# A change to a kernel

A Trainium2 kernel in raw Bass. Each change is traced through the code before it is run; then its result is given, and at the end why.

## The inputs

The reference program's inputs, by name, type and shape:

~~~text
x: float32 [2, 1024, 256]
ctx_1024: float32 [2, 77, 256]
mask_Bx1xSxS2_bk1: bool [2, 1, 1024, 77]
mask_Bx1xSxS2_ik1: int32 [2, 1, 1024, 77]
mask_BxSxS2_ik1: int32 [2, 1024, 77]
mask_BxS2_bf1: bool [2, 77]
L0_xattn_Wq: float32 [256, 256]
L0_xattn_bq: float32 [256]
L0_xattn_Wk: float32 [256, 256]
L0_xattn_bk: float32 [256]
L0_xattn_Wv: float32 [256, 256]
L0_xattn_bv: float32 [256]
L0_xattn_Wo: float32 [256, 256]
L0_xattn_bo: float32 [256]
L0_ffn_gate_w: float32 [8, 256]
L0_ffn_gate_b: float32 [8]
L0_ffn_expert_w: float32 [8, 256, 256]
L0_ffn_expert_b: float32 [8, 256]
L1_xattn_wq: float32 [256, 256]
L1_xattn_wk: float32 [256, 256]
L1_xattn_wv: float32 [256, 256]
L1_xattn_wo: float32 [256, 256]
L1_xattn_bo: float32 [256]
L1_ffn_rhs: float32 [256, 256]
L2_xattn_gamma: float32 [256]
L2_xattn_beta: float32 [256]
L2_ffn_gate_weight: float32 [8, 256]
L2_ffn_e_score_correction_bias: float32 [8]
L2_ffn_gate_proj: float32 [8, 128, 256]
L2_ffn_up_proj: float32 [8, 128, 256]
L2_ffn_down_proj: float32 [8, 256, 128]
L3_xattn_Wq: float32 [256, 1024]
L3_xattn_Wk: float32 [256, 256]
L3_xattn_Wv: float32 [256, 256]
L3_xattn_Wo: float32 [1024, 256]
L3_xattn_rel_pos_bias: float32 [16, 768]
L3_ffn_router_w: float32 [256, 8]
L3_ffn_router_b: float32 [8]
L3_ffn_w1: float32 [8, 256, 1024]
L3_ffn_b1: float32 [8, 1024]
L3_ffn_w2: float32 [8, 1024, 256]
L3_ffn_b2: float32 [8, 256]
L3_ffn_ow1: float32 [256, 1024]
L3_ffn_ob1: float32 [1024]
L3_ffn_ow2: float32 [1024, 256]
L3_ffn_ob2: float32 [256]
~~~

## The kernel

This version passes the check below. Parts that the changes do not touch are left out, as marked.

~~~python
import numpy as np
import concourse.bass as bass
from concourse import mybir
from contextlib import ExitStack
F32 = mybir.dt.float32
F32R = mybir.dt.float32r
BF16 = mybir.dt.bfloat16
I32 = mybir.dt.int32
U8 = mybir.dt.uint8
ALU = mybir.AluOpType
ACT = mybir.ActivationFunctionType
AX = mybir.AxisListType
P = 128
NT = 16
TB = 8
D = 256
CL = 77
HC = 8 * CL
QC = 4 * CL
NEG = -float(2 ** 50)
MAGIC = 12582912.0
NJ = 23
CAP = 320
OVER = 2048 - CAP
NS3 = 8 * CAP + OVER
BLK0 = [0, 1, 3, 4, 6]
BLKN = [2, 3, 2, 3, 2]
C_IDX = 0
C_THR = 8
C_TRI = 16
C_END = 80
C_E320 = 264
C_KIND = 272
C_VIND = 276
C_IDX4 = 531
C_ALL = 535
class Lane:
    def __init__(self, sem, clock):
        self.sem, self.n, self.prog, self.seen = sem, 0, [], {}
        self.t, self.at, self.clock = 0.0, 0.0, clock
    def wait(self, *toks):
        for k in toks:
            if k is None:
                continue
            if isinstance(k, list):
                self.wait(*k)
                continue
            sem, v, t = k
            self.at = max(self.at, t)
            if self.seen.get(sem, 0) < v:
                self.seen[sem] = v
                self.prog.append((0, sem, v))
    def put(self, cost, fn, sem, inc):
        start = max(self.t, self.at)
        self.t = start + cost
        self.at = 0.0
        self.prog.append((1, fn, sem, inc))
        self.clock["emitted"] += 1
        self.clock["last"] = self.t
        return self.t
    def quiet(self, cost, fn):
        self.put(cost, fn, None, 0)
    def do(self, cost, fn, late=120.0):
        t = self.put(cost, fn, self.sem, 1)
        self.n += 1
        self.clock["last"] = t + late
        return (self.sem, self.n, t + late)
    def play(self, eng):
        for kind, a, *b in self.prog:
            if kind == 0:
                eng.wait_ge(a, b[0])
            else:
                i = a(eng)
                if b[0] is not None:
                    i.then_inc(b[0], b[1])
class Ring:
    def __init__(self, n):
        self.q = [(i, []) for i in range(n)]
    def get(self):
        while not self.q:
            yield
        return self.q.pop(0)
    def free(self, i, *toks):
        self.q.append((i, list(toks)))
    def after(self, *toks):
        self.q = [(i, t + list(toks)) for i, t in self.q]
def bc(ap, dims):
    return bass.AP(tensor=ap.tensor, offset=ap.offset, ap=[list(ap.ap[0])] + [list(d) for d in dims])
def build_model(nc, I, out, last=8):
    ctx = ExitStack()
    with ctx:
        def sb(name, shape, dt=F32):
            return ctx.enter_context(nc.sbuf_tensor("s_" + name, shape, dt))
        def sem(name):
            return ctx.enter_context(nc.semaphore("q_" + name))
        clock = {"emitted": 0, "last": 0.0}
        PE, AC, DV, PO, SP = (Lane(sem(n), clock) for n in ("pe", "act", "dve", "pool", "sp"))
        ps = ctx.enter_context(nc.psum_tensor("ps", [P, 8, 512], F32))
        X = sb("X", [P, NT, D])
        XN = sb("XN", [P, NT, D])
        XNT = sb("XNT", [P, 2, 2, 512])
        QT = sb("QT", [P, 2, 2, 512])
        PB = sb("PB", [P, 3, 640])
        PT = sb("PT", [P, 2, 640])
        ATT = sb("ATT", [P, 2, D])
        OT = sb("OT", [P, 2, 2, 128])
        R1 = sb("R1", [P, 8600])
        R2 = sb("R2", [P, 6144])
        R3 = sb("R3", [P, 2560])
        R4 = sb("R4", [P, 2048])
        CT = sb("CT", [P, 2, 2, CL])
        CTS = sb("CTS", [P, 2, 2, CL])
        CN = sb("CN", [P, 2, D + 1])
        CST = sb("CST", [P, C_ALL])
        ROPE = sb("ROPE", [P, TB, 2, 64])
        IDN = sb("IDN", [P, P])
        SELF = sb("SELF", [P, 640])
        VAUG = sb("VAUG", [P, 2, 16, 17])
        KT = sb("KT", [P, 2, CL])
        ONE1 = sb("ONE1", [1, P])
        XS = sb("XS", [P, 2, D])
        XST = sb("XST", [P, 2, 2, 128])
        YB = sb("YB", [P, 3, D])
        GA = sb("GA", [P, 4, D])
        HB = sb("HB", [P, 2, 2, 128])
        HT = sb("HT", [P, 2, 128])
        LG = sb("LG", [P, 2, 8, 8])
        RT = sb("RT", [P, 2, 12, 64])
        RV = sb("RV", [P, 2, 24, 8])
        SLOT = sb("SLOT", [P, 2, 2, 8], I32)
        EIDF = sb("EIDF", [P, 2, 24])
        EID = sb("EID", [P, 2, 24], I32)
        ST = sb("ST", [P, 4, 24])
        SM = sb("SM", [P, 4, 32])
        SMI = sb("SMI", [P, 4, 4], I32)
        MX = sb("MX", [P, 4, 8])
        REC = sb("REC", [P, 4, 8])
        ONES = sb("ONES", [33, P], F32R)
        BR = sb("BR", [33, 2816], F32R)
        MKR = sb("MKR", [97, 4096], BF16)
        MK = MKR[0:CL, :].rearrange("p (l n) -> p l n", l=2)
        MROW = MKR[96:97, 0:2 * QC].rearrange("p (b n) -> p b n", b=2)
        ZROW = MKR[96:97, 1024:1160]
        SELB = sb("SELB", [CL, QC], BF16)
        UB = sb("UB", [P, P], BF16)
        OB = sb("OB", [P, P], BF16)
        MB = sb("MB", [P, 2, 84], BF16)
        RSQ = sb("RSQ", [P, 2, 256], BF16)
        RSC = sb("RSC", [P, 256])
        LSC = sb("LSC", [P, 2, 4, 4])
        GB = sb("GB", [P, 32])
        GBET = sb("GBET", [P, 2, D])
        QB = sb("QB", [P, 2])
        KB = sb("KB", [P, 2])
        GW = sb("GW", [P, 3, 2, 8])
        B1 = sb("B1", [P, 9, 8])
        xs_d = [nc.dram_tensor(f"xs{b}", [NJ * P, D], F32, kind="Internal").ap() for b in range(2)]
        ys_d = [nc.dram_tensor(f"ys{b}", [NJ * P, D], F32, kind="Internal").ap() for b in range(2)]
        xs3_d = nc.dram_tensor("xs3", [NS3, D], F32, kind="Internal").ap()
        ys3_d = nc.dram_tensor("ys3", [NS3, D], F32, kind="Internal").ap()
        def cst(col, dims, parts=P):
            return bc(CST[0:parts, col:col + 1], dims)
        T = {}
        counts = {}
        dsem = {}
        def dma(lane, key, o, i, cost=650.0, late=2500.0, **kw):
            if key not in dsem:
                dsem[key] = sem("d_" + key)
            counts[key] = counts.get(key, 0) + 16
            t = lane.put(cost, lambda e: e.dma_start(o, i, **kw), dsem[key], 16)
            return (dsem[key], counts[key], t + late)
        def need(*key):
            key = key if len(key) > 1 else key[0]
            while key not in T:
                yield
            return T[key]
        tok = None
        for g in range(4):
            T["x", 0, g] = dma(SP, f"x{g}", X[:, 4 * g:4 * g + 4, :], I["x"][4 * g:4 * g + 4].rearrange("t p d -> p t d"))
            if g == 0:
                dma(SP, "cst", CST[:, :], I["cst"])
                dma(SP, "cst", IDN[:, :], I["idn"])
                dma(SP, "cst", SELF[0:CL, :], I["sel"])
                dma(SP, "cst", CT[:, 0, :, :], I["ctxT"][0].rearrange("(k p) c -> p k c", p=P))
                dma(SP, "cst", CT[:, 1, :, :], I["ctxT"][1].rearrange("(k p) c -> p k c", p=P))
        W0 = R1[:, 0:2048].rearrange("p (w k n) -> p w k n", w=4, k=2)
        W1 = R1[:, 2048:4096].rearrange("p (w k n) -> p w k n", w=4, k=2)
        KX = [R1[:, 4096 + 2252 * l:4096 + 2252 * l + 1232].rearrange("p (b h n) -> p b h n", b=2, h=2) for l in range(2)]
        VX = [R1[:, 4096 + 2252 * l + 1232:4096 + 2252 * (l + 1)].rearrange("p (b h k n) -> p b h k n", b=2, h=2, k=5) for l in range(2)]
        WQ3 = R1[:, 0:2048].rearrange("p (k n) -> p k n", k=2)
        VWO = R1[:, 2048:7168].rearrange("p (b h k n) -> p b h k n", b=2, h=2, k=5)
        KBD = R1[:, 7168:8400].rearrange("p (b g n) -> p b g n", b=2, g=4)
        EW = R2[:, 0:4096].rearrange("p (k e n) -> p k e n", k=2, e=8)
        GU = R2[:, 0:4096].rearrange("p (k e n) -> p k e n", k=2, e=8)
        DN = R2[:, 4096:6144].rearrange("p (e n) -> p e n", e=8)
        VTF = R3[:, 0:2560].rearrange("p (o h n) -> p o h n", o=2, h=2)
        RB = R3[:, 0:2464].rearrange("p (s n) -> p s n", s=2)
        WO3 = R4[:, 0:2048].rearrange("p (r n) -> p r n", r=8)
        QRT = R4[:, 0:2048].rearrange("p (s n) -> p s n", s=4)
        WK3 = QT[:, 0, 0, :].rearrange("p (k n) -> p k n", k=2)
        WV3 = QT[:, 0, 1, :].rearrange("p (k n) -> p k n", k=2)
        KR = QT[:, 1, :, :]
        for w, n in enumerate(("L0_Wk", "L0_Wv", "L0_Wq", "L0_Wo")):
            T["w0", w] = dma(SP, f"w0{w}", W0[:, w], I[n].rearrange("(k p) n -> p k n", p=P))
        dma(SP, "vec", QB[:, :], I["bq"])
        dma(SP, "vec", KB[:, :], I["bk"])
        BVR = GA[0:1, 0, :]
        dma(SP, "vec", BVR, I["bv"])
        MKI = YB[0:CL, :, :].rearrange("p s d -> p (s d)").bitcast(I32)[:, 0:512]
        MKU = MKI.bitcast(U8)
        dma(SP, "vec", MKI, I["m0T"])
        RAW = GA[0:1, 1:3, :]
        T["vec"] = dma(SP, "vec", RAW, I["bo01"])
        dma(SP, "cst2", UB_F := XS[:, 0, 0:128], I["umat"])
        dma(SP, "cst2", ROPE[:, :, :, :], I["rope"])
        dma(SP, "cst2", GB[:, 0:8], I["gb0"].partition_broadcast(P))
        dma(SP, "cst2", GB[:, 8:16], I["cb2"].partition_broadcast(P))
        dma(SP, "cst2", GB[:, 16:24], I["rb3"].partition_broadcast(P))
        dma(SP, "cst2", GBET[:, 0, :], I["gamma"].partition_broadcast(P))
        dma(SP, "cst2", GBET[:, 1, :], I["beta"].partition_broadcast(P))
        for k, n in enumerate(("gw0", "gw2", "rw3")):
            dma(SP, "cst2", GW[:, k], I[n].rearrange("(k p) e -> p k e", p=P))
        dma(SP, "cst2", B1[:, :, :], I["b1"])
        dma(SP, "cst2", CN[0:CL, 0, 0:D], I["ctx"][0])
        T["cst2"] = dma(SP, "cst2", CN[0:CL, 1, 0:D], I["ctx"][1])
        T["cst"] = (dsem["cst"], counts["cst"], 6000.0)
        sco = Ring(2)
        gen = Ring(4)
        rXNT, rQT, rPB, rPT, rATT, rOT = Ring(2), Ring(2), Ring(3), Ring(2), Ring(2), Ring(2)
        rST, rMX, rREC = Ring(4), Ring(4), Ring(4)
        rXS, rXST, rYB, rHB, rHT = Ring(2), Ring(2), Ring(3), Ring(2), Ring(2)
        def bank(g, cols=512, parts=P, off=0):
            return ps[0:parts, 4 + g, off:off + cols]
        def mm(o, l, r, start, stop, n, dt="f", mark=False, tp=None):
            cost = {"f": max(4 * n / 2.4, 107.0), "r": max(n / 2.4, 107.0), "b": max(n / 2.4, 30.0)}[dt]
            f = lambda e: e.matmul(o, l, r, start=start, stop=stop)
            if mark:
                return PE.do(cost, f, late=230.0)
            PE.quiet(cost, f)
        def tr(o, i, parts=P, mark=False):
            f = lambda e: e.transpose(o, i, IDN[0:parts, 0:parts])
            if mark:
                return PE.do(56.0, f, late=230.0)
            PE.quiet(56.0, f)
        def act(o, i, fn, n, **kw):
            return AC.do(60 + 93 * len(kw) + n / 1.2, lambda e: e.activation(o, i, fn, **kw))
        def tt(o, a, b_, op, n):
            return DV.do(65 + n / 0.96, lambda e: e.tensor_tensor(o, a, b_, op=op))
        def ts(o, a, s1, s2, op0, op1, n):
            return DV.do(65 + n / 0.96, lambda e: e.tensor_scalar(o, a, s1, s2, op0=op0, op1=op1)) if op1 is not None else \
                DV.do(65 + n / 0.96, lambda e: e.tensor_scalar(o, a, s1, None, op0=op0))
        def stt(o, a, s, b_, op0, op1, n):
            return DV.do(65 + n / 0.96, lambda e: e.scalar_tensor_tensor(o, a, s, b_, op0=op0, op1=op1))
        def red(o, a, op, n, negate=False):
            return DV.do(65 + n / 0.96, lambda e: e.tensor_reduce(o, a, axis=AX.X, op=op, negate=negate))
        def vcopy(o, a, n):
            return DV.do(65 + n / 0.96, lambda e: e.tensor_copy(o, a))
        def recip(o, a, n):
            return DV.do(65 + 6.4 * n, lambda e: e.reciprocal(o, a))
        def pts(o, a, s1, s2, op0, op1, n):
            return PO.do(200 + n / 1.2, lambda e: e.tensor_scalar(o, a, s1, s2, op0=op0, op1=op1))
        def ptt(o, a, b_, op, n):
            return PO.do(150 + 2.5 * n / 1.2, lambda e: e.tensor_tensor(o, a, b_, op=op))
        def consts():
            Z = XST[:, :, :, :].rearrange("p a b c -> p (a b c)")
            z = DV.do(300, lambda e: e.memset(Z, 0.0))
            SP.wait(z)
            for k, (d, n) in enumerate(((xs_d[0], NJ * 2 * P), (xs_d[1], NJ * 2 * P), (xs3_d, NS3 * 2))):
                full = n // 2 // P * 2 * P
                T["zero", k] = dma(SP, f"z{k}", d[0:full // 2, :].rearrange("(p r) d -> p (r d)", p=P), bc(Z[:, 0:1], [[0, full // 2 // P], [1, 256]]))
                if full < n:
                    T["zero", k] = dma(SP, f"z{k}", d[full // 2:, :], Z[0:(n - full) // 2, 0:256])
            rXST.after(T["zero", 0], T["zero", 1], T["zero", 2])
            yield
            DV.wait(T["cst"])
            DV.do(100, lambda e: e.memset(PB[:, :, HC:640], 0.0))
            DV.do(100, lambda e: e.memset(CN[0:CL, :, D:D + 1], 1.0))
            DV.do(100, lambda e: e.memset(VAUG[0:CL, :, :, 16:17], 1.0))
            T["sel"] = vcopy(SELB[:, :], SELF[0:CL, 0:QC], QC)
            DV.do(100, lambda e: e.memset(ONE1[:, :], 1.0))
            DV.do(100, lambda e: e.memset(ZROW, 0.0))
            DV.do(100, lambda e: e.memset(MB[:, :, :], 0.0))
            DV.do(100, lambda e: e.memset(OB[:, :], 1.0))
            DV.do(100, lambda e: e.memset(BR[:, :].bitcast(F32), 0.0))
            ONF = HB[0:33, 0, 0, :]
            o = DV.do(100, lambda e: e.memset(ONF, 1.0))
            DV.wait(o)
            o = vcopy(ONES[:, :], ONF, P)
            rHB.after(o)
            yield
            DV.wait(T["vec"])
            T["mk", 0] = ts(MK[:, 0, :], MKU, NEG, None, ALU.mult, None, 2048)
            rYB.after(T["mk", 0])
            h = vcopy(BR[0:1, 2304:2816], RAW, 512)
            DV.wait(h, o)
            T["br", 0] = tt(BR[32:33, 2304:2816], RAW.rearrange("p s d -> p (s d)"), BR[0:1, 2304:2816].bitcast(F32), ALU.subtract, 512)
            yield
            DV.wait(T["cst2"])
            T["cst2b"] = vcopy(UB[:, :], UB_F, P)
            rXS.after(T["cst2b"])
            T["cts"] = ts(CTS[:, :, :, :], CT[:, :, :, :], 1.0 / 16, None, ALU.mult, None, 308)
            yield
        def ln4(src, toks, dst, wfree):
            s, fr = yield from rST.get()
            DV.wait(fr, toks)
            sm = SM[:, s]
            for i in range(4):
                a = DV.do(335, lambda e, i=i: e.bn_stats(ST[:, s, 6 * i:6 * i + 6], src[:, i, :]))
            yield
            DV.wait(a)
# ... lines 311 to 316 left out
            v1 = ts(ve, var, 0.0, 1e-5, ALU.max, ALU.add, 4)
            PO.wait(v1)
            pts(nm, mean, -1.0, 0.0, ALU.mult, ALU.add, 4)
            w = pts(h, ve, -0.5, 0.0, ALU.mult, ALU.add, 4)
# ... lines 321 to 326 left out
            yield
            PO.wait(k, w)
            for _ in range(3):
                k = ptt(a_, y, y, ALU.mult, 4)
                PO.wait(k)
                k = ptt(b_, a_, h, ALU.mult, 4)
                PO.wait(k)
                k = pts(a_, b_, 1.5, 1.0, ALU.add, ALU.mult, 4)
                PO.wait(k)
                k = ptt(y, y, a_, ALU.mult, 4)
                PO.wait(k)
                yield
            PO.wait(wfree)
            for i in range(4):
                k = pts(dst[:, i, :], src[:, i, :], nm[:, i:i + 1], y[:, i:i + 1], ALU.add, ALU.mult, 660)
# ... lines 342 to 345 left out
        def xn_chunk(b, c, layer):
            t0 = 8 * b + 4 * c
            toks = []
            if layer == 0:
                toks.append((yield from need("x", 0, 2 * b + c)))
            else:
                for t in range(t0, t0 + 4):
                    toks.append((yield from need("x", layer, t)))
            k = yield from ln4(X[:, t0:t0 + 4, :], toks, XN[:, t0:t0 + 4, :], xfree.get((b, c), []))
            T["xn", layer, b, c] = k
            return k
        def xn_turn(b, c, k):
# ... lines 358 to 360 left out
            for i in range(2):
                g, gf = yield from gen.get()
                PE.wait(gf, k)
                for j in range(2):
                    for h in range(2):
                        p = tr(bank(g, 128, off=128 * (2 * j + h)), XN[:, t0 + 2 * i + j, 128 * h:128 * h + 128], mark=(j + h == 2))
                AC.wait(fr, p)
                o = XNT[:, s, :, 256 * i:256 * i + 256].rearrange("p h (j n) -> p j h n", j=2)
                done.append(act(o, bank(g).rearrange("p (j h n) -> p j h n", j=2, h=2), ACT.Copy, 512))
# ... lines 370 to 373 left out
        WA = [W0, W1]
        def kv01(l, b):
            yield from need("sel")
            w = WA[l]
            for h in range(2):
                g, gf = yield from gen.get()
                PE.wait(gf, T["cst"], (yield from need(f"w{l}", 0)))
                for k in range(2):
                    p = mm(bank(g, CL), w[:, 0, k, 128 * h:128 * h + 128], CT[:, b, k, :], k == 0, k == 1, CL, mark=k == 1)
                kt = KT[:, b, :]
                DV.wait(p, T.get(("kt", b)), T["vec"])
                if l == 0:
                    a = ts(kt, bank(g, CL), KB[:, h:h + 1], None, ALU.add, None, CL)
                else:
                    a = vcopy(kt, bank(g, CL), CL)
                gen.free(g, a)
                DV.wait(a, T["cst"])
                a = tt(KX[l][:, b, h, :].rearrange("p (j c) -> p j c", j=4), bc(kt, [[0, 4], [1, CL]]), cst(C_KIND, [[1, 4], [0, CL]]), ALU.mult, QC)
                T["kt", b] = a
                T["kx", l, b, h] = a
                yield
            g, gf = yield from gen.get()
            PE.wait(gf, (yield from need(f"w{l}", 1)), T["vec"])
            for k in range(2):
                p = mm(bank(g, D, CL), CT[:, b, k, :], w[:, 1, k, :], k == 0, k == 1 and l == 1, D, mark=k == 1)
            if l == 0:
                p = mm(bank(g, D, CL), ONE1[0:1, 0:CL], BVR, False, True, D, mark=True)
            AC.wait(p, T.get(("va", b)), T["sel"])
            a = act(VAUG[0:CL, b, :, 0:16], bank(g, D, CL).rearrange("p (h d) -> p h d", h=16), ACT.Copy, D)
            gen.free(g, a)
            yield
            for h in range(2):
                g, gf = yield from gen.get()
                PE.wait(gf, a)
                for j in range(5):
                    n = 17 * BLKN[j]
                    h0 = 8 * h + BLK0[j]
                    r = VAUG[0:CL, b, h0:h0 + BLKN[j], :].rearrange("p h d -> p (h d)")
                    p = mm(bank(g, n, off=51 * j), SELF[0:CL, 128 * j:128 * j + 128], r, True, True, n, mark=j == 4)
                for j in range(5):
                    n = 17 * BLKN[j]
# ... lines 415 to 421 left out
        def lnq01(l, b, c):
# ... lines 423 to 428 left out
            for h in range(2):
                g, gf = yield from gen.get()
                PE.wait(gf, done, (yield from need(f"w{l}", 2)))
                for k in range(2):
                    p = mm(bank(g), w[:, 2, k, 128 * h:128 * h + 128], XNT[:, s, k, :], k == 0, k == 1, 512, mark=k == 1)
                AC.wait(p, fr)
                if l == 0:
                    AC.wait(T["vec"])
                    a.append(act(QT[:, q, h, :], bank(g), ACT.Identity, 512, bias=QB[:, h:h + 1]))
                else:
# ... lines 439 to 444 left out
        def softmax(sl, mask):
# ... lines 446 to 455 left out
            yield
            AC.wait(a)
            a = act(PB[:, e, 0:HC], PB[:, e, 0:HC], ACT.Exp, HC)
            yield
            return e, a
        def turn(e, tok):
            u, uf = yield from rPT.get()
            g, gf = yield from gen.get()
            PE.wait(gf, tok)
            for j in range(4):
                p = tr(bank(g, 128, off=128 * j), PB[:, e, 128 * j:128 * j + 128], mark=j == 3)
            AC.wait(uf, p)
            a1 = act(PT[:, u, 0:512], bank(g), ACT.Copy, 512)
            gen.free(g, a1)
# ... lines 470 to 520 left out
        def tail01(l, t):
# ... lines 522 to 529 left out
            rATT.free(o, p)
            AC.wait(p, uf)
            a = act(OT[:, u, :, :].rearrange("p k n -> p (k n)"), bank(g, 256), ACT.Copy, 256)
            gen.free(g, a)
# ... lines 534 to 547 left out
            yield
        def first_max(v, oh, tmp, m, n, idx, tok, g=8):
            DV.wait(tok)
            a = red(m, v, ALU.max, g * n)
            DV.wait(a)
# ... lines 553 to 566 left out
        def RV_SCR(m, g):
            return bass.AP(tensor=m.tensor, offset=m.offset + 8, ap=[list(m.ap[0]), [1, g]])
        def r8(b, k):
            return RT[:, b, k, :].rearrange("p (t e) -> p t e", e=8)
        def logits(b, layer, wi, bias):
            outs = []
            for c in range(2):
                k = yield from xn_chunk(b, c, layer)
                s, done, pt = yield from xn_turn(b, c, k)
                g, gf = yield from gen.get()
                PE.wait(gf, done, T["cst2"])
                for i in range(4):
                    for k in range(2):
                        p = mm(bank(g, 8, off=8 * i), XNT[:, s, k, 128 * i:128 * i + 128], GW[:, wi, k, :], k == 0, k == 1, 8, mark=i + k == 4)
                rXNT.free(s, p)
                xfree[b, c] = pt
                DV.wait(p, T.get(("lgfree", b)), T["cst2"])
                o = LG[:, b, 4 * c:4 * c + 4, :]
                src = bank(g, 32).rearrange("p (t e) -> p t e", e=8)
                if bias is None:
                    a = vcopy(o, src, 32)
                else:
                    a = tt(o, src, bc(GB[:, bias:bias + 1], [[0, 4], [1, 8]]), ALU.add, 32)
                gen.free(g, a)
                outs.append(a)
                yield
            return outs
        def dispatch(b, layer, oh1, oh2, tok):
            DV.wait(tok, T.get(("mbfree", b)))
            a = tt(MB[:, b, 0:64], RT[:, b, oh1, :], RT[:, b, oh2, :], ALU.add, 64)
            yield
# ... lines 598 to 636 left out
            yield
            sl = vcopy(SLOT[:, b, :, :], sf, 16)
            t3 = XST_E(b)
            a = tt(t3, bc(end[0:1, :], [[0, NJ], [1, 8]]), cst(C_END, [[8, NJ], [1, 8]], 1), ALU.is_le, NJ * 8)
            DV.wait(a)
            yield
# ... lines 643 to 646 left out
            yield
            PO.wait(sl, T["zero", b], T.get(("xsfree", b)), T["xn", layer, b, 0], T["xn", layer, b, 1])
            sc = []
            for t in range(8):
                for k in range(2):
                    sc = scatter(b, xs_d[b], XN[:, 8 * b + t, :], SLOT[:, b, k, t:t + 1])
                yield
            T["xs", layer, b] = sc
            for c in range(2):
                xfree[b, c] = xfree[b, c] + [sc]
        def XST_E(b):
            return RT[0:1, b, 2:5, :].rearrange("p k n -> p (k n)")[:, 0:8 * NJ].rearrange("p (j e) -> p j e", e=8)
        def scatter(b, dst, src, idx):
            key = f"sc{b}"
            if key not in dsem:
                dsem[key] = sem("d_" + key)
            counts[key] = counts.get(key, 0) + 16
            t = PO.put(1040, lambda e: e.indirect_dma_start(out=dst[:, :], out_offset=bass.IndirectOffsetOnAxis(ap=idx, axis=0), in_=src, in_offset=None), dsem[key], 16)
            return (dsem[key], counts[key], t + 2500)
        def gather(key, src, dst, idx):
            if key not in dsem:
                dsem[key] = sem("d_" + key)
            counts[key] = counts.get(key, 0) + 16
            t = PO.put(1040, lambda e: e.indirect_dma_start(out=dst, out_offset=None, in_=src[:, :], in_offset=bass.IndirectOffsetOnAxis(ap=idx, axis=0)), dsem[key], 16)
            return (dsem[key], counts[key], t + 2500)
        def route0(b):
            lg = yield from logits(b, 1, 0, 0)
            l8 = LG[:, b]
            rv = lambda k: RV[:, b, k, :]
            a = yield from first_max(l8, r8(b, 0), r8(b, 8), rv(0), 8, C_IDX, lg)
            DV.wait(a)
            a = stt(r8(b, 2), r8(b, 0), -1e30, l8, ALU.mult, ALU.add, 64)
            yield
            a = yield from first_max(r8(b, 2), r8(b, 1), r8(b, 8), rv(2), 8, C_IDX, a)
            T["lgfree", b] = a
            d = tt(rv(4), rv(2), rv(0), ALU.subtract, 8)
            AC.wait(d)
            e = act(rv(5), rv(4), ACT.Exp, 8)
            yield
            DV.wait(e)
            s = ts(rv(4), rv(5), 1.0, None, ALU.add, None, 8)
            DV.wait(s)
            s = recip(rv(6), rv(4), 8)
            DV.wait(s)
            s = tt(rv(7), rv(5), rv(6), ALU.mult, 8)
            T["gate", 1, b] = s
            yield from dispatch(b, 1, 0, 1, a)
        def route2(b):
            lg = yield from logits(b, 5, 1, None)
            l8 = LG[:, b]
            rv = lambda k: RV[:, b, k, :]
            AC.wait(lg)
            a = act(r8(b, 0), l8, ACT.Exp, 64, scale=-1.0)
            T["lgfree", b] = a
# ... lines 701 to 750 left out
        def expert(layer, b, j):
# ... lines 752 to 765 left out
            rXS.free(s, p)
            AC.wait(p, uf)
            a = act(XST[:, u, :, :].rearrange("p k n -> p (k n)"), bank(g, 256), ACT.Copy, 256)
            gen.free(g, a)
# ... lines 770 to 786 left out
            else:
# ... lines 788 to 795 left out
                yield
                AC.wait(p, hf)
                a = act(HB[:, hb, 0, :], bank(g, 128), ACT.Tanh, 128, scale=0.5)
                yield
# ... lines 800 to 809 left out
                rHB.free(hb, p)
                AC.wait(p, tf)
                a = act(HT[:, ht, :], bank(g, 128), ACT.Copy, 128)
                gen.free(g, a)
# ... lines 814 to 823 left out
            if j % 2:
                AC.wait(p, yf)
                a = act(YB[:, y, :], bank(g, D), ACT.Copy, D)
            else:
# ... lines 828 to 836 left out
        EWF = R2[:, :]
        def load_eid(e, b, j):
            if "r" not in regs:
                regs["r"] = e.alloc_register("eidr")
            i = e.reg_load(regs["r"], EID[0:1, b, j:j + 1])
            regs["v"] = e.snap(regs["r"], min_val=0, max_val=7)
            return i
        def combine(layer, b, t):
# ... lines 845 to 849 left out
            s, sf = yield from rGA.get()
            PO.wait(sf, ys)
            for k in range(2):
                gs.append((2 * s + k, gather(f"ga{s}{k}", ys_d[b], GA[:, 2 * s + k, :], SLOT[:, b, k, t:t + 1])))
# ... lines 854 to 867 left out
        def rhs_quant():
# ... lines 869 to 886 left out
            for k in range(2):
                g, gf = yield from gen.get()
                PE.wait(gf, a, T["cst"])
                for h in range(2):
                    p = tr(bank(g, 128, off=128 * h), raw[:, h, 128 * k:128 * k + 128], mark=h == 1)
                AC.wait(p)
                c = act(RSQ[:, k, :], bank(g, 256), ACT.Copy, 256)
                gen.free(g, c)
# ... lines 895 to 902 left out
            for h in range(2):
                p = mm(bank(g, 128, off=128 * h), onf, raw[:, h, 0:128], True, True, 128, mark=h == 1)
            AC.wait(p)
            T["rhs"] = [act(RSC[:, :], bank(g, 256), ACT.Copy, 256), c]
            gen.free(g, T["rhs"][0])
# ... lines 908 to 910 left out
        QTB = sb("QTB", [P, 2, 2, 128], BF16)
        rQTB = Ring(2)
        def quant(b, c):
# ... lines 914 to 940 left out
            for i in range(4):
# ... lines 942 to 946 left out
                pts_.append(p)
                AC.wait(p, uf)
                q = act(QTB[:, u, :, :].rearrange("p k n -> p (k n)"), bank(g, 256), ACT.Copy, 256)
                gen.free(g, q)
# ... lines 951 to 969 left out
        def att2(b, c):
# ... lines 971 to 986 left out
            yield
            AC.wait(a, ef)
            for i in range(4):
                x = act(PB[:, e, CL * i:CL * i + CL], bank(g, CL, off=CL * i), ACT.Exp, CL, bias=MX[:, m, i:i + 1])
# ... lines 991 to 998 left out
            rPB.free(e, p)
            AC.wait(p, uf)
            a = act(PT[0:CL, u, 0:512], bank(g, 512, CL), ACT.Copy, 512)
            gen.free(g, a)
            yield
            O = XN[:, t0:t0 + 4, :]
# ... lines 1005 to 1017 left out
            for i in range(4):
                PO.wait(T["x", 4, t0 + i], T["cst2"])
                z = ptt(X[:, t0 + i, :], X[:, t0 + i, :], GBET[:, 1, :], ALU.add, 256)
            k = yield from ln4(O, [v], O, [])
# ... lines 1022 to 1036 left out
        def prep3():
# ... lines 1038 to 1059 left out
            for b in range(2):
# ... lines 1061 to 1085 left out
                T["krfree"] = [a, p]
                AC.wait(p, z1)
                yield
                v = bank(g, QC).rearrange("p (h c) -> p h c", c=CL)
# ... lines 1090 to 1096 left out
                for kv in range(4):
# ... lines 1098 to 1104 left out
                    yield
                DV.wait(p, z2, T.get("vtfree"))
                for pr in range(8):
                    kv = pr // 2
# ... lines 1109 to 1113 left out
                for h in range(2):
                    for j in range(5):
# ... lines 1116 to 1118 left out
                        for n, q in enumerate(prs):
                            p = mm(bank(g, D), VTF[:, q % 2, h, 128 * j:128 * j + 128], WO3[:, 4 * h + q, :], n == 0, n == len(prs) - 1, D, mark=True)
                        AC.wait(p, used)
                        w = act(VWO[:, b, h, j, :], bank(g, D), ACT.Copy, D)
                        gen.free(g, w)
# ... lines 1124 to 1132 left out
        def ln3(b, c):
            k = yield from xn_chunk(b, c, 6)
            s, done, pt = yield from xn_turn(b, c, k)
            xfree[b, c] = pt
            T["q3", b, c] = (s, done)
            T["q3use", b, c] = []
        def att3(t, h):
# ... lines 1140 to 1165 left out
            yield
            PO.wait(a)
            a = ptt(QT[:, u, 0, :], QT[:, u, 0, :], QT[:, u, 1, :], ALU.add, 512)
            yield
# ... lines 1170 to 1173 left out
            rT1.free(u, p)
            AC.wait(p, wf)
            a = act(QRT[:, w, :], bank(g), ACT.Copy, 512)
            gen.free(g, a)
# ... lines 1178 to 1193 left out
            r, rf = yield from rREC.get()
            DV.wait(tok, rf)
            p8 = PB[:, e, 0:HC].rearrange("p (h c) -> p h c", c=CL)
            m, mf = yield from rMX.get()
# ... lines 1198 to 1226 left out
        def route3(b):
# ... lines 1228 to 1288 left out
            yield
            PO.wait(sl, T["zero", 2], T["xn", 7, b, 0], T["xn", 7, b, 1])
            for t in range(8):
                sc = scatter(b, xs3_d, XN[:, 8 * b + t, :], SLOT[:, b, 0, t:t + 1])
# ... lines 1293 to 1298 left out
        FW = [R2[:, 0:4096], XN[:, :, :].rearrange("p t d -> p (t d)")]
        FWD = []
# ... lines 1301 to 1320 left out
        def ffn3(e, r0, n, final):
# ... lines 1322 to 1330 left out
            full, rest = n // 128, n % 128
            SP.wait(sf, T["xs3", 0], T["xs3", 1], [T["x", 7, t] for t in range(NT)])
            d = dma(SP, f"x3{s}", XS3[:, s, 0:full, :], xs3_d[r0:r0 + 128 * full, :].rearrange("(t p) d -> p t d", p=P))
            if rest:
# ... lines 1335 to 1353 left out
            for m in range(8):
                g, gf = yield from gen.get()
                PE.wait(gf, xt, fw)
                for k in range(2):
                    p = mm(bank(g, n), w1[:, k, 128 * m:128 * m + 128], XT3[u][:, k, 0:n], k == 0, k == 1, n, mark=k == 1)
                AC.wait(p, vf)
                a = act(HT3[v][:, m, 0:n], bank(g, n), ACT.Relu, n, bias=B1[:, e, m:m + 1])
                gen.free(g, a)
# ... lines 1362 to 1392 left out
        def final3(t):
            ys = yield from need("ys3")
            while len(ys) < NY3:
                yield
            s, sf = yield from rGA.get()
            PO.wait(sf, ys)
            d = gather(f"ga{s}0", ys3_d, GA[:, 2 * s, :], SLOT[:, t // 8, 0, t % 8:t % 8 + 1])
            yield
            DV.wait(d)
            a = tt(X[:, t, :], X[:, t, :], GA[:, 2 * s, :], ALU.add, D)
            rGA.free(s, a)
            T["x", 8, t] = a
            yield
        def store(t):
            a = yield from need("x", last, t)
            SP.wait(a)
            T["out", t] = dma(SP, "out", out[t], X[:, t, :])
            yield
# ... lines 1411 to 1434 left out
        def rhs_quant_after():
            SP.wait(T["mk", 1])
            yield from rhs_quant()
# ... lines 1438 to 1468 left out
        def prep3_after():
            yield from need("br", 3)
            yield from need("rhs")
            SP.wait((yield from need("mk", 2)))
            DV.wait(T["br", 3])
            yield from prep3()
        def stream(b):
            out_ = []
            if last >= 1:
                out_ += [kv01(0, b)]
                for c in range(2):
                    out_.append(lnq01(0, b, c))
                for t in range(8 * b, 8 * b + 8):
                    out_ += [att01(0, t, 0), att01(0, t, 1), tail01(0, t)]
            if last >= 2:
                out_.append(route0(b))
                out_ += [expert(1, b, j) for j in range(NJ)]
                out_ += [combine(1, b, t) for t in range(8)]
            if last >= 3:
                out_.append(kv01(1, b))
                for c in range(2):
                    out_.append(lnq01(1, b, c))
                for t in range(8 * b, 8 * b + 8):
                    out_ += [att01(1, t, 0), att01(1, t, 1), tail01(1, t)]
            if last >= 4:
                out_ += [quant(b, 0), quant(b, 1)]
            if last >= 5:
                out_ += [att2(b, 0), att2(b, 1)]
            if last >= 6:
                out_.append(route2(b))
                out_ += [expert(5, b, j) for j in range(NJ)]
                out_ += [combine(5, b, t) for t in range(8)]
            if last >= 7:
                for c in range(2):
                    out_.append(ln3(b, c))
                    for t in range(8 * b + 4 * c, 8 * b + 4 * c + 4):
                        out_ += [att3(t, 0), att3(t, 1)]
            if last >= 8:
                out_.append(route3(b))
            return out_
        def joint():
            out_ = [consts(), loads()]
            if last >= 5:
                out_.append(loads2())
            if last >= 6:
                out_.append(loads3())
            if last >= 7:
                out_.append(prep3_after())
            if last >= 8:
                out_ += [weights3(e) for e in range(9)]
            return out_
        def ends():
            out_ = []
            if last >= 8:
                out_ += [ffn3(*c) for c in chunks3]
                out_ += [final3(t) for t in range(NT)]
            return out_ + [store(t) for t in range(NT)]
        streams = [(joint(), 3, 0.0), (stream(0), 5, 0.0), (stream(1), 5, 4000.0), (ends(), 3, 0.0)]
        active = []
        pend = [list(s[0]) for s in streams]
        idle = 0
        while any(pend) or active:
            for k, (_, w, bias) in enumerate(streams):
                while pend[k] and sum(a[1] == k for a in active) < w:
                    active.append([bias, k, pend[k].pop(0)])
            moved = False
            for a in sorted(active, key=lambda a: a[0]):
                was = clock["emitted"]
                try:
                    next(a[2])
                except StopIteration:
                    active.remove(a)
                    moved = True
                if clock["emitted"] != was:
                    a[0] = clock["last"]
                    moved = True
                if moved:
                    break
            idle = 0 if moved else idle + 1
            if idle > 4:
                raise RuntimeError("no task can go on: " + str(active))
        SP.wait(T["out", NT - 1], [(dsem[k], v, 0.0) for k, v in counts.items() if k[0:2] in ("ys", "sc", "z0", "z1", "z2")])
        with nc.Block() as block:
            @block.sync
            def _(e):
                SP.play(e)
            @block.gpsimd
            def _(e):
                PO.play(e)
            @block.scalar
            def _(e):
                AC.play(e)
            @block.vector
            def _(e):
                DV.play(e)
            @block.tensor
            def _(e):
                PE.play(e)
_OUTS = [((2, 1024, 256), 'float32')]
def _layout(A):
    f32 = np.float32
    L = {}
    a = {k: np.asarray(v) for k, v in A.items()}
    L["x"] = a["x"].reshape(NT, P, D)
    ctx = a["ctx_1024"]
    L["ctx"] = ctx
    L["ctxT"] = ctx.transpose(0, 2, 1)
    L["m0T"] = a["mask_Bx1xSxS2_bk1"].reshape(2048, CL).T.copy().view(np.int32)
    L["m1T"] = a["mask_Bx1xSxS2_ik1"].reshape(2048, CL).T
# ... lines 1578 to 1630 left out
def kernel(**inputs):
    import concourse.bacc as _bacc
    from concourse.bass_utils import run_bass_kernel_spmd as _run
    nc = _bacc.Bacc("TRN2", target_bir_lowering=False, num_devices=1)
    L = _layout(inputs)
    arrays = {f"in_{k}_dram": v for k, v in L.items()}
    I = {k: nc.dram_tensor(f"in_{k}_dram", v.shape, mybir.dt.from_np(v.dtype), kind="ExternalInput").ap() for k, v in L.items()}
    o = nc.dram_tensor("out_0_dram", (NT, P, D), F32, kind="ExternalOutput").ap()
    build_model(nc, I, o)
    r = _run(nc, [arrays], core_ids=[0])
    return r.results[0]["out_0_dram"].reshape(2, 1024, D)
~~~

## The check

Each version is built for the chip and then run in the instruction-level simulator with its race detector on. The run must end, and the outputs must be finite and agree with the reference within bounds. A version can fail by a data race, a semaphore race, a deadlock, NaN or inf, wrong values, a read of memory that it has not written, or a refusal by the build. The simulator fills memory that was never written with NaN and refuses most reads of bytes that still belong to an earlier tile.

## Change 1, to the kernel above

~~~diff
--- before.py
+++ after.py
@@ -34,10 +34,17 @@
 C_VIND = 276
 C_IDX4 = 531
 C_ALL = 535
+class Token:
+    __slots__ = ("sem", "v", "t")
+    def __init__(self):
+        self.sem, self.v, self.t = None, None, None
+class Steps:
+    def __init__(self):
+        self.ops, self.held = [], {}
 class Lane:
-    def __init__(self, sem, clock):
-        self.sem, self.n, self.prog, self.seen = sem, 0, [], {}
-        self.t, self.at, self.clock = 0.0, 0.0, clock
+    def __init__(self, sem, box):
+        self.sem, self.n, self.prog, self.seen, self.box = sem, 0, [], {}, box
+        self.t = 0.0
     def wait(self, *toks):
         for k in toks:
             if k is None:
@@ -45,26 +52,33 @@
             if isinstance(k, list):
                 self.wait(*k)
                 continue
-            sem, v, t = k
-            self.at = max(self.at, t)
-            if self.seen.get(sem, 0) < v:
-                self.seen[sem] = v
-                self.prog.append((0, sem, v))
-    def put(self, cost, fn, sem, inc):
-        start = max(self.t, self.at)
+            self.box.held.setdefault(self, []).append(k)
+    def put(self, cost, fn, counter=None, late=0.0):
+        tok = Token() if counter is not None else None
+        self.box.ops.append((self, self.box.held.pop(self, []), cost, fn, counter, tok, late))
+        return tok
+    def quiet(self, cost, fn):
+        self.put(cost, fn)
+    def own(self):
+        self.n += 1
+        return self.sem, self.n, 1
+    def do(self, cost, fn, late=120.0):
+        return self.put(cost, fn, self.own, late)
+    def commit(self, op):
+        _, waits, cost, fn, counter, tok, late = op
+        start = self.t
+        for k in waits:
+            start = max(start, k.t)
+            if self.seen.get(k.sem, 0) < k.v:
+                self.seen[k.sem] = k.v
+                self.prog.append((0, k.sem, k.v))
         self.t = start + cost
-        self.at = 0.0
-        self.prog.append((1, fn, sem, inc))
-        self.clock["emitted"] += 1
-        self.clock["last"] = self.t
-        return self.t
-    def quiet(self, cost, fn):
-        self.put(cost, fn, None, 0)
-    def do(self, cost, fn, late=120.0):
-        t = self.put(cost, fn, self.sem, 1)
-        self.n += 1
-        self.clock["last"] = t + late
-        return (self.sem, self.n, t + late)
+        if counter is None:
+            self.prog.append((1, fn, None, 0))
+        else:
+            tok.sem, tok.v, inc = counter()
+            tok.t = self.t + late
+            self.prog.append((1, fn, tok.sem, inc))
     def play(self, eng):
         for kind, a, *b in self.prog:
             if kind == 0:
@@ -93,8 +107,8 @@
             return ctx.enter_context(nc.sbuf_tensor("s_" + name, shape, dt))
         def sem(name):
             return ctx.enter_context(nc.semaphore("q_" + name))
-        clock = {"emitted": 0, "last": 0.0}
-        PE, AC, DV, PO, SP = (Lane(sem(n), clock) for n in ("pe", "act", "dve", "pool", "sp"))
+        box = Steps()
+        PE, AC, DV, PO, SP = (Lane(sem(n), box) for n in ("pe", "act", "dve", "pool", "sp"))
         ps = ctx.enter_context(nc.psum_tensor("ps", [P, 8, 512], F32))
         X = sb("X", [P, NT, D])
         XN = sb("XN", [P, NT, D])
@@ -163,12 +177,18 @@
         T = {}
         counts = {}
         dsem = {}
-        def dma(lane, key, o, i, cost=650.0, late=2500.0, **kw):
+        def arrives(key):
             if key not in dsem:
                 dsem[key] = sem("d_" + key)
-            counts[key] = counts.get(key, 0) + 16
-            t = lane.put(cost, lambda e: e.dma_start(o, i, **kw), dsem[key], 16)
-            return (dsem[key], counts[key], t + late)
+            def counter():
+                counts[key] = counts.get(key, 0) + 16
+                return dsem[key], counts[key], 16
+            return counter
+        def dma(lane, key, o, i, cost=650.0, late=2000.0, **kw):
+            n = 1
+            for st, c in o.ap:
+                n *= c
+            return lane.put(cost, lambda e: e.dma_start(o, i, **kw), arrives(key), late + n * 4 / 330)
         def need(*key):
             key = key if len(key) > 1 else key[0]
             while key not in T:
@@ -182,7 +202,7 @@
                 dma(SP, "cst", IDN[:, :], I["idn"])
                 dma(SP, "cst", SELF[0:CL, :], I["sel"])
                 dma(SP, "cst", CT[:, 0, :, :], I["ctxT"][0].rearrange("(k p) c -> p k c", p=P))
-                dma(SP, "cst", CT[:, 1, :, :], I["ctxT"][1].rearrange("(k p) c -> p k c", p=P))
+                T["cst"] = dma(SP, "cst", CT[:, 1, :, :], I["ctxT"][1].rearrange("(k p) c -> p k c", p=P))
         W0 = R1[:, 0:2048].rearrange("p (w k n) -> p w k n", w=4, k=2)
         W1 = R1[:, 2048:4096].rearrange("p (w k n) -> p w k n", w=4, k=2)
         KX = [R1[:, 4096 + 2252 * l:4096 + 2252 * l + 1232].rearrange("p (b h n) -> p b h n", b=2, h=2) for l in range(2)]
@@ -223,7 +243,6 @@
         dma(SP, "cst2", B1[:, :, :], I["b1"])
         dma(SP, "cst2", CN[0:CL, 0, 0:D], I["ctx"][0])
         T["cst2"] = dma(SP, "cst2", CN[0:CL, 1, 0:D], I["ctx"][1])
-        T["cst"] = (dsem["cst"], counts["cst"], 6000.0)
         sco = Ring(2)
         gen = Ring(4)
         rXNT, rQT, rPB, rPT, rATT, rOT = Ring(2), Ring(2), Ring(3), Ring(2), Ring(2), Ring(2)
@@ -240,8 +259,8 @@
         def tr(o, i, parts=P, mark=False):
             f = lambda e: e.transpose(o, i, IDN[0:parts, 0:parts])
             if mark:
-                return PE.do(56.0, f, late=230.0)
-            PE.quiet(56.0, f)
+                return PE.do(107.0, f, late=230.0)
+            PE.quiet(107.0, f)
         def act(o, i, fn, n, **kw):
             return AC.do(60 + 93 * len(kw) + n / 1.2, lambda e: e.activation(o, i, fn, **kw))
         def tt(o, a, b_, op, n):
@@ -281,11 +300,11 @@
             DV.do(100, lambda e: e.memset(ZROW, 0.0))
             DV.do(100, lambda e: e.memset(MB[:, :, :], 0.0))
             DV.do(100, lambda e: e.memset(OB[:, :], 1.0))
-            DV.do(100, lambda e: e.memset(BR[:, :].bitcast(F32), 0.0))
+            T["zbr"] = DV.do(100, lambda e: e.memset(BR[:, :].bitcast(F32), 0.0))
             ONF = HB[0:33, 0, 0, :]
             o = DV.do(100, lambda e: e.memset(ONF, 1.0))
             DV.wait(o)
-            o = vcopy(ONES[:, :], ONF, P)
+            T["ones"] = o = vcopy(ONES[:, :], ONF, P)
             rHB.after(o)
             yield
             DV.wait(T["vec"])
@@ -393,7 +412,7 @@
                 T["kx", l, b, h] = a
                 yield
             g, gf = yield from gen.get()
-            PE.wait(gf, (yield from need(f"w{l}", 1)), T["vec"])
+            PE.wait(gf, (yield from need(f"w{l}", 1)), T["vec"], (yield from need("ones")))
             for k in range(2):
                 p = mm(bank(g, D, CL), CT[:, b, k, :], w[:, 1, k, :], k == 0, k == 1 and l == 1, D, mark=k == 1)
             if l == 0:
@@ -657,18 +676,9 @@
         def XST_E(b):
             return RT[0:1, b, 2:5, :].rearrange("p k n -> p (k n)")[:, 0:8 * NJ].rearrange("p (j e) -> p j e", e=8)
         def scatter(b, dst, src, idx):
-            key = f"sc{b}"
-            if key not in dsem:
-                dsem[key] = sem("d_" + key)
-            counts[key] = counts.get(key, 0) + 16
-            t = PO.put(1040, lambda e: e.indirect_dma_start(out=dst[:, :], out_offset=bass.IndirectOffsetOnAxis(ap=idx, axis=0), in_=src, in_offset=None), dsem[key], 16)
-            return (dsem[key], counts[key], t + 2500)
+            return PO.put(1040, lambda e: e.indirect_dma_start(out=dst[:, :], out_offset=bass.IndirectOffsetOnAxis(ap=idx, axis=0), in_=src, in_offset=None), arrives(f"sc{b}"), 2400)
         def gather(key, src, dst, idx):
-            if key not in dsem:
-                dsem[key] = sem("d_" + key)
-            counts[key] = counts.get(key, 0) + 16
-            t = PO.put(1040, lambda e: e.indirect_dma_start(out=dst, out_offset=None, in_=src[:, :], in_offset=bass.IndirectOffsetOnAxis(ap=idx, axis=0)), dsem[key], 16)
-            return (dsem[key], counts[key], t + 2500)
+            return PO.put(1040, lambda e: e.indirect_dma_start(out=dst, out_offset=None, in_=src[:, :], in_offset=bass.IndirectOffsetOnAxis(ap=idx, axis=0)), arrives(key), 2400)
         def route0(b):
             lg = yield from logits(b, 1, 0, 0)
             l8 = LG[:, b]
@@ -1523,31 +1533,60 @@
                 out_ += [ffn3(*c) for c in chunks3]
                 out_ += [final3(t) for t in range(NT)]
             return out_ + [store(t) for t in range(NT)]
-        streams = [(joint(), 3, 0.0), (stream(0), 5, 0.0), (stream(1), 5, 4000.0), (ends(), 3, 0.0)]
+        def take(ops):
+            for op in ops:
+                op[0].commit(op)
+        def begin(op):
+            t = op[0].t
+            for k in op[1]:
+                if k.v is None:
+                    return None
+                t = max(t, k.t)
+            return t
+        take(box.ops)
+        streams = [(joint(), 3, 1), (stream(0), 5, 0), (stream(1), 5, 2), (ends(), 3, 3)]
         active = []
         pend = [list(s[0]) for s in streams]
-        idle = 0
+        seq = 0
         while any(pend) or active:
-            for k, (_, w, bias) in enumerate(streams):
+            for k, (_, w, prio) in enumerate(streams):
                 while pend[k] and sum(a[1] == k for a in active) < w:
-                    active.append([bias, k, pend[k].pop(0)])
+                    active.append([(prio, seq), k, pend[k].pop(0), [], {}])
+                    seq += 1
+            active.sort(key=lambda a: a[0])
             moved = False
-            for a in sorted(active, key=lambda a: a[0]):
-                was = clock["emitted"]
+            for a in list(active):
+                if a[3]:
+                    continue
+                box.ops, box.held = [], a[4]
                 try:
                     next(a[2])
                 except StopIteration:
                     active.remove(a)
                     moved = True
-                if clock["emitted"] != was:
-                    a[0] = clock["last"]
-                    moved = True
-                if moved:
-                    break
-            idle = 0 if moved else idle + 1
-            if idle > 4:
+                a[3], a[4] = box.ops, box.held
+                if a[3] and a not in active:
+                    active.append(a)
+                    a[2] = iter(())
+            best = None
+            for a in active:
+                if not a[3]:
+                    continue
+                own = [op[5] for op in a[3]]
+                if any(k.v is None and k not in own for op in a[3] for k in op[1]):
+                    continue
+                t = begin(a[3][0])
+                if best is None or t < best[0]:
+                    best = (t, a)
+            if best is not None:
+                take(best[1][3])
+                best[1][3] = []
+            elif not moved:
                 raise RuntimeError("no task can go on: " + str(active))
-        SP.wait(T["out", NT - 1], [(dsem[k], v, 0.0) for k, v in counts.items() if k[0:2] in ("ys", "sc", "z0", "z1", "z2")])
+        for k, v in counts.items():
+            if k == "out" or k[0:2] in ("ys", "sc", "z0", "z1", "z2"):
+                SP.prog.append((0, dsem[k], v))
+        print("EST", [l.t for l in (PE, AC, DV, PO, SP)])
         with nc.Block() as block:
             @block.sync
             def _(e):
~~~

### Trace

1. Hunks in order.
- `Token`, `Steps` and `Lane`: waits go to `box.held`, instructions to `box.ops`; `commit` later assigns semaphore values and writes `prog`.
- `box` replaces `clock`.
- `arrives`/`dma`: the DMA count moves to commit time, and the latency estimate uses the shape of `o`.
- `T["cst"]` becomes the token of the fifth `cst` DMA; the hand-made tuple goes.
- `tr` cost 56 becomes 107.
- `consts`: names `T["zbr"]` and `T["ones"]`.
- `kv01`: PE also waits on `ones`.
- `scatter`/`gather`: use `arrives`.
- Driver loop: picks the step with the earliest start; the tail waits on total counts.
No buffer, bank, shape or index changes.

2. Can a wait be lost? Before, `wait` wrote into the lane at once. Now `self.box.held.setdefault(self, []).append(k)` keeps it until the same task's next `put` on that lane, where `held.pop(self, [])` attaches it. Across a yield the driver saves it: `a[3], a[4] = box.ops, box.held`, and restores it with `box.held = [], a[4]`. Example: in `consts`, `SP.wait(z)` is followed by the zeroing DMAs in the same step. In `prep3`, `AC.wait(p, z1)` then `yield` stays with that task. The task's own instructions remain covered. What goes is the accidental cover one task gave another; step 5 looks at that.

3. Are values assigned consistently with program order? `own()` increments `n` at commit, and the same commit appends to `prog`, so value n belongs to the nth marked instruction of the lane. For DMAs `counter()` adds 16 at commit. First trip: the opening list is committed by `take(box.ops)` in emission order, so the `cst` DMAs get 16, 32, 48, 64, 80 and `T["cst"]` is 80, the full count. `T["vec"]` and `T["cst2"]` are likewise the last tokens of their keys, so no partial value of several in-flight DMAs is used there. `z2` can have two DMAs, and the second token is kept. `sc0`: a dispatch issues 16 scatters, 8 steps of 2, and keeps the last, 256. The Trainium skill's DMA page warns that an intermediate count proves nothing about which DMA landed; these printed waits take the group's full count.

4. Can a step commit against a token without a value? The driver skips a step when `k.v is None and k not in own`. A token in `own` is produced earlier in the same list, because a wait can only name an existing token, and `take` commits in that order. So `commit` never compares with None. `begin(a[3][0])` sees the first op only, whose waits cannot be own tokens; it returns a number. A ring slot released with uncommitted tokens can be taken early, yet the taker's instruction stays blocked until the releaser is committed. Waits therefore name only instructions already in some lane, so the emitted streams always have a legal order and cannot deadlock on the chip.

5. Cross-task cover: does something now run first on PE that relied on another task's wait? `tr` reads `IDN`, loaded under `cst`; the printed part of `xn_turn` waits only `PE.wait(gf, k)` (lines 358 to 360 are left out). Estimated times: x0 lands near 650 + 2000 + 1589 = 4239; `ln4` then needs three Newton trips of about 1150 and four normalisations of 750, so its transposes start near 12000 or later. `kv01(0,0)` needs `w0,0`, the tenth DMA: 6500 + 2000 + 794 = 9294, and its first PE wait includes `T["cst"]`. The earliest-start rule commits it first, and the wait stays ahead of all later PE work.

6. `ONE1`. The matmul `ONE1[0:1, 0:CL], BVR` reads a DVE memset. Before the diff PE waited only for w, `vec` and gf. Now `(yield from need("ones"))` is waited; the `ones` copy follows the `ONE1` memset in the same `consts` step, on DVE, which the Trainium skill's TensorE page gives as strict FIFO, and its count includes the memset's own increment. `BVR` is covered by `T["vec"]`. Closed by that added argument.

7. Other constants. `VAUG` column 16 is set before `T["sel"]`; ACT waits `T["sel"]` before its copy, and PE waits on that copy. `CST` in the `kv01` DVE multiply is covered by `DV.wait(a, T["cst"])`. The `BR` memset precedes `DV.wait(o)`, whose count exceeds it, so the later copy into `BR[0:1, ...]` is ordered. `T["zbr"]` has no reader in the diff; a dead name. Whether `loads` or `loads2` touch `BR` without it cannot be told, since those lines are left out.

8. Driver liveness. A finishing task with pending ops is put back with `iter(())`, its ops commit, and the next `next` ends it. `active.remove(a)` compares lists, but each has a unique `seq`, so the right one goes. The error now fires on one idle pass rather than five. It requires every task to yield without ops and none to end; the printed yields follow instructions or wait on a ring or key. First pass: `consts` emits the `Z` memset. Middle: `scatter` pairs commit each step. Last: `store` waits on `T["x", 8, t]`, then emits its DMA. A ring cycle over `rQT` would need chunk 1 to overtake chunk 0; the sort by `(prio, seq)` and the earlier x arrival favour chunk 0.

9. Register use: `load_eid` keeps one `regs["v"]` filled during `play`. Ops of one step stay contiguous as before, since `take` commits a whole step; the using lines in `expert` are left out.

10. Signatures. `put(cost, fn, counter, late)`: the printed users (`dma`, `scatter`, `gather`, `do`, `quiet`) match. `for st, c in o.ap` fits access patterns, the form `bc` also builds. Argument `UB_F := XS[:, 0, 0:128]` is an access pattern too.

11. Tail: SP waits are written for `out`, `ys*`, `sc*`, `z*` at total counts, 16 stores giving `out` ≥ 256. That is at least as strong as waiting for the last store's token.

12. Weighing: the scheduler keeps every explicit dependency, and the riskiest new access is PE reading `ONE1` (or `IDN`) under a changed order; `need("ones")` and the `T["cst"]` wait in `kv01` close these. The remaining risk is a cross-task race in unseen loaders, possible rather than shown. The forecast is a pass.

Verdict before the run: it passes the check (chance of passing: 66 in 100).

### Result

The version passed the check.

## Why change 1 passed

A near version failed with a data race:

~~~text
RaceCondition: Single-core race (core 0)
READ(s_ONE1) without proper synchronization with prior op WRITE(s_ONE1) which is DVE instruction #15, but this READ is only synchronized with DVE instructions through #0.
Prior Instruction I-4188 : DVE Memset out=[dt.float32@s_ONE1_set:[[128, 1], [1, 128]]] mode=Const constant=1065353216  update:S[q_dve]++1
Current Instruction I-7460 :  PE Matmult out=[dt.float32@ps_set+3584:[[4096, 77], [1, 256]]] in=[dt.float32@s_GA_set:[[1024, 1], [1, 256]], dt.float32@s_ONE1_set:[[128, 1], [1, 77]]] start_tensor_calc=False stop_tensor_calc=True tile_size=(32, 128) tile_position=(0, 0)  update:S[q_pe]++1
~~~

From that version to this one:

~~~diff
--- before.py
+++ after.py
@@ -301,9 +301,9 @@
             DV.do(100, lambda e: e.memset(MB[:, :, :], 0.0))
             DV.do(100, lambda e: e.memset(OB[:, :], 1.0))
-            DV.do(100, lambda e: e.memset(BR[:, :].bitcast(F32), 0.0))
+            T["zbr"] = DV.do(100, lambda e: e.memset(BR[:, :].bitcast(F32), 0.0))
             ONF = HB[0:33, 0, 0, :]
             o = DV.do(100, lambda e: e.memset(ONF, 1.0))
             DV.wait(o)
-            o = vcopy(ONES[:, :], ONF, P)
+            T["ones"] = o = vcopy(ONES[:, :], ONF, P)
             rHB.after(o)
             yield
@@ -413,5 +413,5 @@
                 yield
             g, gf = yield from gen.get()
-            PE.wait(gf, (yield from need(f"w{l}", 1)), T["vec"])
+            PE.wait(gf, (yield from need(f"w{l}", 1)), T["vec"], (yield from need("ones")))
             for k in range(2):
                 p = mm(bank(g, D, CL), CT[:, b, k, :], w[:, 1, k, :], k == 0, k == 1 and l == 1, D, mark=k == 1)
~~~

The weakest place is the `kv01` matmul reading `ONE1[0:1, 0:CL]`, which DVE fills by `memset(ONE1[:, :], 1.0)`. `need("sel")` only makes the Python generator hold until the name exists; it puts no wait on PE. The later `AC.wait(..., T["sel"])` orders ACT, not this matmul.

The near version's message names exactly that pair: the PE Matmult with `s_ONE1` and `s_GA` (`BVR`) inputs, and Memset DVE #15, with PE synchronised with DVE only through #0. Its output offset 3584 is 7 × 512, the last `gen` bank; the "through #0" shows that `gf` for it supplied no DVE token covering the memset.

The passing version names the `ONES` copy `T["ones"]` and adds `(yield from need("ones"))` to `PE.wait`. That copy is marked after the `ONE1` memset on the same DVE lane, and the Trainium skill's TensorE page calls VectorE strict FIFO. Its count therefore covers the memset.

The rule, from the message and the code: with no drain or barrier between the two, a reader on another engine needs, in its own queue ahead of the read, a semaphore wait that reaches the writer's count, directly or through an engine that has itself waited for it. The first kernel passed without this argument; likely an earlier PE wait, placed by the old emission order, covered it. `T["zbr"]` plays no part in the named pair.

The trace in hindsight. The forecast was right. Step 6 decided it: it found that the old wait named only w, `vec` and `gf`, and that the added argument covers the memset; the near run confirms the first and the passing run bears out the second. Step 5 had asked the right question, lost cross-task cover. Recounted: x0 at 4239, `w0,0` at 9294, a Newton trip about 1158 with the 120 delays, `sc0` 256 after the first dispatch, `out` 256.

Step 5 on `IDN`, step 7 on readers of `BR`, step 8 on the `rQT` order and step 9 on the register rested on left-out lines or estimates. The simulator pass settles those doubts for this schedule only; the chip was not run.

To carry over. When a change reorders how tasks' instructions are emitted onto engine queues, check each cross-engine constant for a wait by the reading engine itself; a generator's hold on a name, or a wait by another engine that the reader does not in turn wait for, does not order that read.
